# A change to a kernel

A Trainium2 kernel in raw Bass. Each change is traced through the code before it is run; then its result is given, and at the end why.

## The inputs

From the reference program:

~~~python
kernel_name = 'mk_conv_preact_d2_conv_nchw512_r4_e65bf3'
~~~

The reference program's inputs, by name, type and shape:

~~~text
x: float32 [32, 128, 56, 56]
L0_conv_w_offset: float32 [3, 1, 3]
L0_conv_w_deform: float32 [1, 1, 3]
L0_conv_b_deform: float32 [1]
L1_conv_k1_w: float32 [64, 128]
L1_conv_k1_b: float32 [64]
L1_conv_k1_g: float32 [64]
L1_conv_k1_be: float32 [64]
L1_conv_k1_m: float32 [64]
L1_conv_k1_v: float32 [64]
L1_conv_k2_w: float32 [64, 64]
L1_conv_k2_b: float32 [64]
L1_conv_k2_g: float32 [64]
L1_conv_k2_be: float32 [64]
L1_conv_k2_m: float32 [64]
L1_conv_k2_v: float32 [64]
L1_conv_q1_w: float32 [64, 128]
L1_conv_q1_b: float32 [64]
L1_conv_q1_g: float32 [64]
L1_conv_q1_be: float32 [64]
L1_conv_q1_m: float32 [64]
L1_conv_q1_v: float32 [64]
L1_conv_q2_w: float32 [64, 64]
L1_conv_q2_b: float32 [64]
L1_conv_q2_g: float32 [64]
L1_conv_q2_be: float32 [64]
L1_conv_q2_m: float32 [64]
L1_conv_q2_v: float32 [64]
L1_conv_v_w: float32 [64, 128]
L1_conv_v_b: float32 [64]
L1_conv_w_w: float32 [128, 64]
L1_conv_w_b: float32 [128]
~~~

## The kernel

This version passes the check below. Parts that the changes do not touch are left out, as marked.

~~~python
from contextlib import ExitStack
import concourse.bass as bass
from concourse import mybir
F32 = mybir.dt.float32
F32R = mybir.dt.float32r
I32 = mybir.dt.int32
ALU = mybir.AluOpType
ACT = mybir.ActivationFunctionType
AX = mybir.AxisListType
P = 128
NIMG = 32
ROUND = 4
ROUNDS = (NIMG - 4) // ROUND
H = W = 56
HALO = 4
HD = 64
GN = 4
EPS = 1e-5
NEG = -1e30
LN3 = 1.0986122886681098
TAPS = 3
UNITS = 7
STRIPS = 7
SIDE = 8
UPIX = SIDE * SIDE
SPIX = UNITS * UPIX
CHUNKS = 7
BLOCKS = 8
COLUMNS = 7
PROWS = H + 2 * HALO
BPIX = PROWS * SIDE
PAIRS = 4
KEYS = 4 * UPIX
TILES = 25
BATCH = 448
RAWPIX = H * W
RAWS = 4
RING = 5
EPAIRS = (TILES + 1) // 2
ESTRIPS = 4
SCALE, TRANSPOSE, CONTEXT, FINAL = 1, 3, 5, 6
G_SLOT = [-10, -6, -3, 1, 5, 8, 11]
RELU_FIRST = (0, 3)
QUERIES_LATER = (0, 2, 3, 6)
X1_SLOT = [-3, 2, 3, 9, 10, 14, 17]
V_SLOT = [-8, -7, -4, -1, 4, 7, 10]
CH = dict(aggr=12, p1=12, c1=13, d1=14, p3=15, c3=19, d4=20, a4=21, p4=21, d6=25,
          a6=25, d7=26, p7=26, c4=28, d9=28, p11=31, pw=32, c6=36, d13=37)
FIRST_UP = (3, 3, 2)
CH_OF = {0: dict(CH, d6=22), 1: dict(CH, d6=29, a6=29, d7=30, p7=30, c4=31, d9=31, p11=33, pw=34)}
STATS_1 = {4: (0,), 5: (1,), 6: (2,), 8: (3,), 10: (4,), 12: (5, 6)}
STATS = {-3: (0,), 2: (1,), 4: (2,), 6: (3,), 8: (4,), 10: (5,), 11: (6,)}
LOAD = 19
STORE = 13
PIECES = 4
AWAKE = {CH["c3"]: 9, CH["c4"]: 5}
CHAIN_READS = ((2, "d1"), (4, "d4"), (13, "d9"), (15, "d13"))
N_DG, N_PG, N_CG, N_AG = 15, 32, 4, 4
def half_tile(h):
    return divmod(h, UNITS)
def last_tile(s):
    return (UNITS * s + UNITS - 1) // 2
def special(t):
    return t < TILES - 1 and half_tile(2 * t)[0] != half_tile(2 * t + 1)[0]
# ... lines 65 to 78 left out
def outside(t):
    return beyond(2 * t) + ("lower",) + beyond(2 * t + 1)
KINDS = []
# ... lines 82 to 84 left out
class Image:
    def __init__(self, offset, register=None):
        self.offset, self.register = offset, register
    def __add__(self, n):
        return Image(self.offset + n, self.register)
    def exists(self):
        return self.register is not None or 0 <= self.offset < NIMG
    def parity(self):
        return self.offset % 2
    def index(self):
        return self.offset if self.register is None else self.register * ROUND + self.offset
class Event:
    def __init__(self, sem, per, step=1):
        self.sem, self.per, self.step = sem, per, step
        self.before, self.here = 0, 0
    def next(self, n=1):
        self.here += n
        return self.sem
    def count(self, m, k):
        return max(0, m.offset // self.step * self.per + k - self.before)
    def end_part(self, rounds):
        self.before += self.here * rounds
        self.here = 0
def g_slots(m):
    return [at - (FIRST_UP[g] if m.offset == 0 and g < len(FIRST_UP) else 0) for g, at in enumerate(G_SLOT)]
def ch(m):
    return CH_OF.get(m.offset, CH)
def lagged(n, t, lag):
    return (n, t - lag) if t >= lag else (n + -1, t - lag + TILES)
def slots(first, last, drain=0, register=None):
    for o in range(first, last + 1):
        for t in range(TILES):
            yield Image(o, register), t
    for t in range(drain):
        yield Image(last + 1, register), t
def build(nc, x, par, w1, w2, wv, wo, bo, bv, wg, out):
    with ExitStack() as ctx:
        def sb(name, shape, dt=F32):
            return ctx.enter_context(nc.sbuf_tensor(name, shape, dt))
        def sem(name):
            return ctx.enter_context(nc.semaphore(name))
        ident = sb("ident", [P, P])
        ones = sb("ones", [P, P])
        group_avg = sb("group_avg", [P, P])
# ... lines 129 to 140 left out
        within = sb("within", [P, 2, 16])
        cells = sb("cells", [P, 4, KEYS])
        mask = sb("mask", [P, 2, 2, SIDE, SIDE])
        keep = sb("keep", [P, len(KINDS), KEYS])
        par_s = sb("par_s", [P, 2, 5])
        bn_s = sb("bn_s", [P, 2])
# ... lines 147 to 158 left out
        woT = sb("woT", [P, P])
        wvoT = sb("wvoT", [P, P])
        bv_row = sb("bv_row", [P, P])
        wobv = sb("wobv", [P, P])
        raw = sb("raw", [P, RAWS, RAWPIX])
        xb = sb("xb", [P, PAIRS, CHUNKS, 2, UPIX])
        w1x = sb("w1x", [P, 2, P])
        b1x = sb("b1x", [P, 2])
        hid = sb("hid", [P, SPIX])
        qq = sb("qq", [P, TILES, P])
        kk = sb("kk", [P, BLOCKS, BPIX])
        ksp = sb("ksp", [P, 3, 2, 2 * UPIX])
        v = sb("v", [P, STRIPS, CHUNKS, P])
        v_last = sb("v_last", [P, 4, P])
        e = sb("e", [P, RING, KEYS])
        zmin = sb("zmin", [P, RING])
        zs = sb("zs", [P, RING])
        rz = sb("rz", [P, RING])
        eT = sb("eT", [P, ESTRIPS * UNITS * 2 * UPIX])
        stats = sb("stats", [P, UNITS, 6])
        spread_s = sb("spread_s", [P, GN])
        of_x = sb("of_x", [P, 2 + GN])
        of_x1 = sb("of_x1", [P, 2 + GN])
        in_x = sb("in_x", [P, 2 + GN])
        in_x1 = sb("in_x1", [P, 2 + GN])
        squares = sb("squares", [P, GN])
        g1 = sb("g1", [P, 48])
        hats = sb("hats", [P, TAPS, 2, P])
        hat_sum = sb("hat_sum", [P, P])
        diag = sb("diag", [P, P])
        pooled_row = sb("pooled_row", [P, P])
        junk = sb("junk", [P, P])
        ps_s = [ctx.enter_context(nc.psum_tensor(f"ps_s{i}", [P, 512], F32)) for i in range(2)]
        ps_t = [ctx.enter_context(nc.psum_tensor(f"ps_t{i}", [P, 512], F32)) for i in range(2)]
        ps_o = [ctx.enter_context(nc.psum_tensor(f"ps_o{i}", [P, 512], F32)) for i in range(2)]
        ps_p = ctx.enter_context(nc.psum_tensor("ps_p", [P, 512], F32))
        ps_v = ctx.enter_context(nc.psum_tensor("ps_v", [P, 512], F32))
        def strip_of(m, s):
            return raw[:, m.offset % RAWS, :].rearrange(
                "p (r c) -> p r c", c=W)[:, :, SIDE * s:SIDE * (s + 1)]
        in_par, in_w = sem("in_par"), sem("in_w")
        g_const = sem("g_const")
        g_bn = sem("g_bn")
        v_bn = sem("v_bn")
        in_wg = sem("in_wg")
        x_piece = [sem(f"x_piece{i}") for i in range(PIECES - 1)]
        g_zs = sem("g_zs")
        v_mask = sem("v_mask")
        a_zero = sem("a_zero")
        v_zero = sem("v_zero")
        v_w = sem("v_w")
        t_w = sem("t_w")
        t_vo = sem("t_vo")
        v_tab = sem("v_tab")
        a_hats = sem("a_hats")
        g_keep = sem("g_keep")
        N_ID = 2
        N_IOTA = N_ID + 1 + 4
        N_BAND = N_IOTA + 3 + 4
        events = []
        def event(name, per, step=1):
            events.append(Event(sem(name), per, step))
            return events[-1]
        x_in = [event("x_in0", 16, 2), event("x_in1", 16, 2)]
        stored = [event("stored0", 16, 2), event("stored1", 16, 2)]
        s_done = event("s_done", TILES)
        z_done = event("z_done", TILES)
        e_done = event("e_done", TILES)
        rz_done = event("rz_done", TILES)
        n_done = event("n_done", TILES)
        t_done = event("t_done", TILES)
        eT_done = event("eT_done", EPAIRS)
        c_done = event("c_done", TILES)
        o_done = event("o_done", STRIPS)
        h_ps = event("h_ps", STRIPS)
        h_done = event("h_done", STRIPS)
        qk_ps = event("qk_ps", STRIPS)
        q_done = event("q_done", STRIPS)
        k_done = event("k_done", STRIPS)
        k_copied = [event("k_copied0", 16 * 10), event("k_copied1", 16 * 3)]
        v_ps = event("v_ps", COLUMNS)
        v_done = event("v_done", COLUMNS)
        v_copied = event("v_copied", 16 * 10)
        xb_done = event("xb_done", COLUMNS)
        x1_done = event("x1_done", STRIPS)
        bs_done = event("bs_done", UNITS)
        dg, pg, cg, ag = event("dg", N_DG), event("pg", N_PG), event("cg", N_CG), event("ag", N_AG)
        K_COPIES = [1, 1, 3, 1, 3, 1, 3]
        def copies(g):
            return 16 * sum(K_COPIES[i] for i in range(g % 2, g + 1, 2))
        def items_at(n, t):
            for m, rel in ((n, t), (n + 1, t - TILES)):
                if m.exists():
                    yield m, rel
        def chain_at(n, t):
            for m, rel in ((n + 1, t + TILES), (n + 2, t), (n + 3, t - TILES)):
                if m.exists():
                    yield m, rel
        D, SQ, VE, R, T0, ROOT, POS, ZS, EX, RG, SQ1, VE1, R1, BM, M1G = (
            0, 1, 2, 3, 4, 5, 6, 9, 10, 12, 15, 16, 17, 18, 20)
        MEAN, VAR, APART = 0, 1, 2
        X_A, X_B, Y_A, Y_B = 24, 28, 32, 36
        def col(c, n=1):
            return g1[:, c:c + n]
        def moment(a, c, n=1):
            return a[:, c:c + n]
        def images(first, last, drain=0, register=None):
            with nc.Block() as block:
                @block.sync
                def _(sp):
                    sp.dma_start(par_s[:], par.rearrange("p (a b) -> p a b", a=2)).then_inc(in_par, 16)
                    sp.dma_start(wg_s[:], wg.partition_broadcast(P)).then_inc(in_wg, 16)
                    def load(m):
                        sp.wait_ge(stored[m.parity()].sem, stored[m.parity()].count(m + -4, 16))
                        sp.wait_ge(x_in[m.parity()].sem, x_in[m.parity()].count(m + -2, 16))
                        if m.offset == 0:
                            for i in range(PIECES):
                                pixels = slice(2 * BATCH * i, min(2 * BATCH * (i + 1), RAWPIX))
                                sp.dma_start(raw[:, 0, pixels], x[m.index(), :, pixels]).then_inc(
                                    x_piece[i] if i < PIECES - 1 else x_in[0].next(16), 16)
                            return
                        if m.offset == 1:
                            sp.wait_ge(in_w, 7 * 16)
                        sp.dma_start(raw[:, m.offset % RAWS, :],
                                     x[m.index(), :, :]).then_inc(x_in[m.parity()].next(16), 16)
                    def store(m):
                        sp.wait_ge(o_done.sem, o_done.count(m, STRIPS))
                        sp.dma_start(out[m.index(), :, :],
                                     raw[:, m.offset % RAWS, :]
                                     ).then_inc(stored[m.parity()].next(16), 16)
                    def keys(m, g):
                        copied = k_copied[g % 2]
                        sp.wait_ge(k_done.sem, k_done.count(m, g + 1))
                        sp.wait_ge(copied.sem, copied.count(m, copies(g - 2) if g >= 2 else 0))
                        blocks = slice(g, g + 1 if g < STRIPS - 1 else g + 2)
                        sp.dma_start(kk[HD:P, blocks, 0:BPIX - UPIX],
                                     kk[0:HD, blocks, UPIX:BPIX]).then_inc(copied.next(16), 16)
                        if g >= 2 and g % 2 == 0:
                            s = g - 2
                            sp.dma_start(ksp[0:HD, s // 2, :, :],
                                         kk[0:HD, s:s + 2, BPIX - 2 * UPIX:BPIX]).then_inc(copied.next(16), 16)
                            sp.dma_start(ksp[HD:P, s // 2, :, :],
                                         kk[0:HD, s + 1:s + 3, 0:2 * UPIX]).then_inc(copied.next(16), 16)
                    def values(m, s):
                        sp.wait_ge(v_done.sem, v_done.count(m, min(s + 3, COLUMNS)))
                        sp.wait_ge(v_copied.sem, v_copied.count(m, 32 * (s // 2)))
                        sp.dma_start(v[0:HD, s, :, :], v[HD:P, s - 1, :, :]).then_inc(v_copied.next(16), 16)
                        if s < STRIPS - 2:
                            sp.dma_start(v[HD:P, s, :, :], v[0:HD, s + 1, :, :]).then_inc(v_copied.next(16), 16)
                            return
                        for to in (v[HD:P, s, :, :], v[0:HD, s + 1, :, :]):
                            sp.dma_start(to[:, 0:CHUNKS:2, :], v_last[0:HD, :, :]).then_inc(v_copied.next(16), 16)
                            sp.dma_start(to[:, 1:CHUNKS:2, :], v_last[HD:P, 0:CHUNKS // 2, :]
                                         ).then_inc(v_copied.next(16), 16)
                        sp.dma_start(v[HD:P, s + 1, :, :], v[0:HD, 0, :, :]).then_inc(v_copied.next(16), 16)
                    def slot(n, t):
                        if t == (LOAD if n.offset != -1 else 0) and (n + 3).exists():
                            load(n + 3)
                        for m, rel in items_at(n, t):
                            for g, at in enumerate(g_slots(m)):
                                if rel == at + 2:
                                    keys(m, g)
                            for s in (1, 3, 5):
                                if rel == V_SLOT[min(s + 2, COLUMNS - 1)] + 1:
                                    values(m, s)
                        if t == (STORE if n.exists() else FINAL) and (n + -1).exists():
                            store(n + -1)
                    for n, t in slots(first, last, drain, register):
                        slot(n, t)
                    for transfers in x_in + stored + k_copied + [v_copied]:
                        sp.wait_ge(transfers.sem, transfers.here)
                @block.tensor
                def _(pe):
                    def scores(n, t):
                        s, u = half_tile(2 * t)
                        if special(t):
                            pe.wait_ge(k_copied[0].sem, k_copied[0].count(n, copies(s + 2)))
                            pe.wait_ge(q_done.sem, q_done.count(n, s + 2))
                            window = ksp[:, s // 2, :, :]
                        else:
                            if u < 2:
                                g = min(s + 1, STRIPS - 1)
                                pe.wait_ge(k_copied[g % 2].sem, k_copied[g % 2].count(n, copies(g)))
                                pe.wait_ge(k_copied[(g - 1) % 2].sem, k_copied[(g - 1) % 2].count(n, copies(g - 1)))
                                pe.wait_ge(q_done.sem, q_done.count(n, s + 1))
                            window = kk[:, s:s + 2, UPIX * u:UPIX * (u + 2)]
                        i = (TILES * n.parity() + t) % 2
                        pe.wait_ge(z_done.sem, z_done.count(n, t - 1))
                        nc.tensor.matmul(ps_s[i][:, 0:KEYS].rearrange("p (s h k) -> p h s k", s=2, h=2), qq[:, t, :],
                                         window.rearrange("p h (s k) -> p h s k", s=2),
                                         start=True, stop=True).then_inc(s_done.next(), 1)
                    def transposed(n, t):
                        j = t // 2
                        o = ps_t[(EPAIRS * n.parity() + j) % 2]
                        pe.wait_ge(n_done.sem, n_done.count(n, t + 1))
                        if t % 2 == 0:
                            pe.wait_ge(eT_done.sem, eT_done.count(n, j - 1))
                        base = KEYS * (t % 2)
                        for i in range(2):
                            last = nc.tensor.transpose(
                                o[:, base:base + KEYS].rearrange("p (a s k) -> p s a k", a=2, s=2)[:, i],
                                e[:, t % RING, P * i:P * (i + 1)], ident[:])
                        last.then_inc(t_done.next(), 1)
                    def context(n, t):
                        pe.wait_ge(eT_done.sem, eT_done.count(n, t // 2 + 1))
                        for h in (2 * t, 2 * t + 1):
                            s, u = half_tile(h)
                            if s == STRIPS:
                                continue
                            if u == 0:
                                continue
                            if u == 1:
                                pe.wait_ge(o_done.sem, o_done.count(n, s - 1))
                                if s in (0, 2, 4):
                                    pe.wait_ge(v_done.sem, v_done.count(n, s + 2))
                                else:
                                    pe.wait_ge(v_copied.sem, v_copied.count(n, {1: 32, 3: 64, 5: 160, 6: 160}[s]))
                            o = ps_o[(STRIPS * n.parity() + s) % 2]
                            base = 2 * UNITS * (s % ESTRIPS)
                            last = nc.tensor.matmul(o[:, UPIX * (u - 1):UPIX * (u + 1)], v[:, s, u, :],
                                                    eT[:, UPIX * (base + 2 * u - 1):UPIX * (base + 2 * u + 1)],
                                                    start=(u == 1), stop=False, skip_group_check=True)
                            if u == UNITS - 1:
                                rim = eT[:, UPIX * base:UPIX * (base + 2 * UNITS)].rearrange("p (n k) -> p n k", k=UPIX)
                                last = nc.tensor.matmul(
                                    o[:, 0:SPIX].rearrange("p (n k) -> p n k", k=UPIX)[:, 0:UNITS:UNITS - 1, :],
                                    v[:, s, 0, :], rim[:, 0:2 * UNITS:2 * UNITS - 1, :], start=False, stop=True,
                                    skip_group_check=True)
                        last.then_inc(c_done.next(), 1)
                    def hidden(m, g):
                        if g == 0:
                            pe.wait_ge(pg.sem, pg.count(m, 32))
                        pe.wait_ge(q_done.sem, q_done.count(m, g))
                        pe.wait_ge(k_done.sem, k_done.count(m, g))
                        nc.tensor.matmul(ps_p[:, 0:SPIX].rearrange("p (r c) -> p r c", c=SIDE), w1x[:, m.parity(), :],
                                         strip_of(m, g), start=True, stop=True).then_inc(h_ps.next(), 1)
                    def query_and_key(m, g):
                        pe.wait_ge(h_done.sem, h_done.count(m, g + 1))
                        nc.tensor.matmul(ps_p[:, 0:SPIX], w2T[:], hid[:], start=True,
                                         stop=True).then_inc(qk_ps.next(), 1)
                    def values(m, b):
                        i = b // 2
                        pe.wait_ge(v_done.sem, v_done.count(m, b))
                        pe.wait_ge(xb_done.sem, xb_done.count(m, min(2 * i + 2, COLUMNS)))
                        held = [k for k, at in CHAIN_READS if ch(m + 2)[at] <= V_SLOT[b]]
                        if held and (m + 2).exists():
                            pe.wait_ge(dg.sem, dg.count(m + 2, max(held)))
                        if (m + 1).exists():
                            held = [k for k, at in CHAIN_READS if ch(m + 1)[at] <= V_SLOT[b] + TILES]
                            pe.wait_ge(dg.sem, dg.count(m + 1, max(held, default=0)))
                        held = [k for k, at in CHAIN_READS if ch(m)[at] <= V_SLOT[b] + 2 * TILES]
                        pe.wait_ge(dg.sem, dg.count(m, max(held)))
                        for j in range(4 if b % 2 == 0 else CHUNKS - 4):
                            pixels = xb[:, i, 4 * (b % 2) + j, :, :].rearrange("p h k -> p (h k)")
                            last = nc.tensor.matmul(ps_v[:, P * j:P * (j + 1)], pixels,
                                                    wvoT[:], start=True, stop=True)
                        last.then_inc(v_ps.next(), 1)
                    def chain(m, at):
                        if at in (ch(m)["c1"], ch(m)["c3"], ch(m)["c4"], ch(m)["c6"]):
                            banks = sum(v_at <= at - TILES for v_at in V_SLOT)
                            if banks:
                                pe.wait_ge(v_done.sem, v_done.count(m + -1, banks))
                            else:
                                banks = sum(v_at <= at for v_at in V_SLOT)
                                pe.wait_ge(v_done.sem, v_done.count(m + -2, banks))
                        if at == ch(m)["c1"]:
                            pe.wait_ge(g_const, N_BAND)
                            pe.wait_ge(dg.sem, dg.count(m, 1))
                            pe.wait_ge(pg.sem, pg.count(m, 1))
                            nc.tensor.matmul(ps_v[:, 0:2 + GN], group_avg[:], of_x[:], start=True,
                                             stop=True).then_inc(cg.next(), 1)
                        if at == ch(m)["c3"]:
                            pe.wait_ge(pg.sem, pg.count(m, 8))
                            nc.tensor.matmul(ps_v[:, 8:8 + P], ones[:], diag[:], start=True, stop=True).then_inc(cg.next(), 1)
                        if at == ch(m)["c4"]:
                            pe.wait_ge(pg.sem, pg.count(m, 21))
                            nc.tensor.matmul(ps_v[:, 0:2 + GN], group_avg[:], of_x1[:], start=True,
                                             stop=True).then_inc(cg.next(), 1)
                        if at == ch(m)["c6"]:
                            pe.wait_ge(pg.sem, pg.count(m, 31))
                            nc.tensor.matmul(ps_v[:, 0:1], w1T[:], col(Y_B + m.parity()), start=True,
                                             stop=True).then_inc(cg.next(), 1)
                    def tables(t):
                        if t == CH["c1"] + 1:
                            pe.wait_ge(g_const, N_ID)
                            pe.wait_ge(v_w, 3)
                            nc.tensor.transpose(ps_p[:, 0:P], w1_s[:], ident[:])
                            nc.tensor.transpose(ps_p[:, P:2 * P], w2_s[:], ident[:])
                            nc.tensor.transpose(ps_p[:, 2 * P:3 * P], wo_s[:], ident[:]).then_inc(t_w, 1)
                        if t == CH["c1"] + 3:
                            pe.wait_ge(v_tab, 3)
                            pe.wait_ge(dg.sem, dg.count(Image(0), 2))
                            nc.tensor.matmul(ps_v[:, 0:P], wv_s[0:HD, :], woT[0:HD, :], start=True, stop=True)
                            nc.tensor.matmul(ps_v[:, P:2 * P], bv_row[0:HD, :], woT[0:HD, :], start=True,
                                             stop=True).then_inc(t_vo, 1)
                        if t == CH["c3"]:
                            pe.wait_ge(v_tab, 5)
                    def awake(count):
                        for _ in range(count):
                            nc.tensor.matmul(ps_s[0][:, 0:TAPS * P], ident[:], band[:].rearrange("p a b -> p (a b)"),
                                             start=True, stop=True)
                    def slot(n, t):
                        if n.offset == first + 1:
                            tables(t)
                        if n.exists():
                            scores(n, t)
                        m, k = lagged(n, t, TRANSPOSE)
                        if m.exists():
                            transposed(m, k)
                        for m, rel in items_at(n, t):
                            for g, at in enumerate(g_slots(m)):
                                if rel == at:
                                    hidden(m, g)
                            if rel in V_SLOT:
                                values(m, V_SLOT.index(rel))
                        m, k = lagged(n, t, CONTEXT)
                        if m.exists():
                            context(m, k)
                        for m, rel in items_at(n, t):
                            for g, at in enumerate(g_slots(m)):
                                if rel == at + 1:
                                    query_and_key(m, g)
                        for m, at in chain_at(n, t):
                            chain(m, at)
                            if m.offset == 0 and at in AWAKE:
                                awake(AWAKE[at])
                    for n, t in slots(first, last, drain, register):
                        slot(n, t)
                @block.scalar
                def _(act):
                    act.wait_ge(v_zero, 2)
                    for s, d in ((w1_s[:], w1), (w2_s[0:HD, 0:HD], w2[0:HD, :]), (w2_s[HD:P, HD:P], w2[HD:P, :]),
                                 (wo_s[:], wo), (bv_s[:], bv), (wv_s[:], wv), (bo_s[:], bo)):
                        act.dma_start(s, d).then_inc(in_w, 16)
                    for to in (qq[:].rearrange("p a b -> p (a b)"), kk[:].rearrange("p a b -> p (a b)"),
                               xb[:, PAIRS - 1, CHUNKS // 2, 1, :]):
                        nc.scalar.activation(to, zero[:].to_broadcast([P, to.shape[1]]),
                                             ACT.Copy).then_inc(a_zero, 1)
                    act.wait_ge(g_zs, 1)
                    act.wait_ge(a_zero, 2)
                    def exponentials(n, t):
                        i = t % RING
                        act.wait_ge(z_done.sem, z_done.count(n, t + 1))
                        act.wait_ge(rz_done.sem, rz_done.count(n, t + 1 - RING))
                        nc.scalar.activation(e[:, i, :], e[:, i, :], ACT.Exp, bias=zmin[:, i:i + 1], scale=-1.0,
                                             accum_out=zs[:, i:i + 1]).then_inc(e_done.next(), 1)
                    def copy(n, j):
                        last = min(2 * j + 1, TILES - 1)
                        act.wait_ge(t_done.sem, t_done.count(n, last + 1))
                        h = 4 * j
                        s = half_tile(h)[0]
                        if s >= ESTRIPS:
                            act.wait_ge(c_done.sem, c_done.count(n, 2 * j + 2 - ESTRIPS * UNITS // 2))
                        else:
                            act.wait_ge(c_done.sem, c_done.count(n + -1, min(TILES, 2 * j + 2 + ESTRIPS * UNITS // 2)))
                        base = 2 * UPIX * (h % (ESTRIPS * UNITS))
                        size = 4 * 2 * UPIX if last == 2 * j + 1 else 2 * UPIX
                        nc.scalar.activation(eT[:, base:base + size], ps_t[(EPAIRS * n.parity() + j) % 2][:, 0:size],
                                             ACT.Copy).then_inc(eT_done.next(), 1)
                    def hidden(m, g):
                        act.wait_ge(h_ps.sem, h_ps.count(m, g + 1))
                        if g == 0:
                            act.wait_ge(dg.sem, dg.count(m, 15))
                        act.wait_ge(qk_ps.sem, qk_ps.count(m, g))
                        nc.scalar.activation(hid[:], ps_p[:, 0:SPIX], ACT.Relu,
                                             bias=b1x[:, m.parity():m.parity() + 1]).then_inc(h_done.next(), 1)
                    def queries(m, g):
                        act.wait_ge(qk_ps.sem, qk_ps.count(m, g + 1))
                        act.wait_ge(s_done.sem, s_done.count(m + -1, last_tile(g) + 1))
                        src = ps_p[0:HD, 0:SPIX].rearrange("p (u k) -> p u k", k=UPIX)
                        first = UNITS * g // 2
                        for b in range(2):
                            units = range((b + g) % 2, UNITS, 2)
                            at = (UNITS * g + units[0]) // 2
                            last = nc.scalar.activation(
                                qq[HD * b:HD * (b + 1), at:at + len(units), UPIX * b:UPIX * (b + 1)],
                                src[:, units[0]:UNITS:2, :], ACT.Relu, bias=bn_t[0:HD, 1:2])
                        last.then_inc(q_done.next(), 1)
                    def keys(m, g):
                        act.wait_ge(qk_ps.sem, qk_ps.count(m, g + 1))
                        act.wait_ge(s_done.sem, s_done.count(m + -1, last_tile(min(g + 1, STRIPS - 1)) + 1))
                        a = kk[0:HD, g, HALO * SIDE + HALO:HALO * SIDE + HALO + 1]
                        to = bass.AP(a.tensor, a.offset, [list(a.ap[0]), [BPIX - HALO, 2], [SIDE, H], [1, HALO]])
                        src = ps_p[HD:P, 0:SPIX].rearrange("p (r h c) -> p h r c", h=2, c=HALO)
                        nc.scalar.activation(to, src, ACT.Relu, bias=bn_t[HD:P, 1:2]).then_inc(k_done.next(), 1)
                    def slot(n, t):
                        m, k = lagged(n, t, TRANSPOSE)
                        if m.exists() and (k % 2 == 1 or k == TILES - 1):
                            copy(m, k // 2)
                        for m, rel in items_at(n, t):
                            for g in RELU_FIRST:
                                if rel == g_slots(m)[g]:
                                    hidden(m, g)
                        if n.exists():
                            exponentials(n, t)
                        for m, rel in items_at(n, t):
                            for g, at in enumerate(g_slots(m)):
                                if rel == at and g not in RELU_FIRST:
                                    hidden(m, g)
                                if rel == at + 1:
                                    keys(m, g)
                                if rel == at + (2 if g in QUERIES_LATER else 1):
                                    queries(m, g)
                        for m, at in chain_at(n, t):
                            if at == ch(m)["a4"]:
                                act.wait_ge(dg.sem, dg.count(m, 9))
                                act.wait_ge(pg.sem, pg.count((m + -1), 15))
                                for k in range(TAPS):
                                    nc.scalar.activation(hats[:, k, 0, :], iota_f[:], ACT.Abs, bias=col(POS + k),
                                                         scale=-1.0).then_inc(ag.next(), 1)
                                for k in range(TAPS) if m.offset == 0 else ():
                                    act.wait_ge(ag.sem, ag.count(m, k + 1))
                                    nc.scalar.activation(hats[:, k, 1, :], hats[:, k, 0, :], ACT.Relu, bias=ones[:, 0:1],
                                                         scale=-1.0).then_inc(a_hats, 1)
                            if at == ch(m)["a6"]:
                                act.wait_ge(dg.sem, dg.count(m, 10))
                                nc.scalar.activation(col(EX), col(ZS), ACT.Exp, bias=nbd[:, 0:1],
                                                     scale=-1.0).then_inc(ag.next(), 1)
                    for n, t in slots(first, last, drain, register):
                        slot(n, t)
                @block.gpsimd
                def _(gp):
                    n = [0]
                    def done(instruction):
                        n[0] += 1
                        instruction.then_inc(g_const, 1)
                        gp.wait_ge(g_const, n[0])
                    done(gp.memset(ident[:], 0.0))
                    done(gp.affine_select(out=ident[:], in_=ident[:], compare_op=ALU.not_equal, fill=1.0,
                                          base=0, pattern=[[-1, P]], channel_multiplier=1))
                    done(gp.memset(ones[:], 1.0))
                    gp.wait_ge(in_par, 16)
# ... lines 591 to 593 left out
                    gp.tensor_tensor(bn_w[:, 1, :], bn_w[:, 0, :], mhalf[:], ALU.pow).then_inc(g_bn, 1)
                    done(gp.iota(iota_i[:], pattern=[[1, P]], base=0, channel_multiplier=0))
                    done(gp.tensor_copy(iota_f[:], iota_i[:]))
                    done(gp.iota(base_i[:], pattern=[[1, TAPS]], base=-1, channel_multiplier=1))
                    done(gp.tensor_copy(base_f[:], base_i[:]))
                    g3 = group_avg[:].rearrange("p (a b) -> p a b", b=GN)
                    done(gp.memset(group_avg[:], 1.0 / GN))
                    done(gp.affine_select(out=g3, in_=g3, compare_op=ALU.is_ge, fill=0.0, base=0,
                                          pattern=[[-GN, P // GN], [0, GN]], channel_multiplier=1))
                    done(gp.affine_select(out=g3, in_=g3, compare_op=ALU.is_ge, fill=0.0, base=GN - 1,
                                          pattern=[[GN, P // GN], [0, GN]], channel_multiplier=-1))
                    done(gp.memset(band[:], 0.0))
                    for j in range(TAPS):
                        done(gp.affine_select(out=band[:, j, :], in_=band[:, j, :], compare_op=ALU.not_equal,
                                              fill=1.0, base=1 - j, pattern=[[-1, P]], channel_multiplier=1))
                    assert n[0] == N_BAND
                    gp.memset(zs[:], 1.0).then_inc(g_zs, 1)
# ... lines 611 to 625 left out
                    def chain(m, at):
                        def steps(first, *instructions):
                            for i, make in enumerate(instructions):
                                gp.wait_ge(pg.sem, pg.count(m, first + i))
                                make().then_inc(pg.next(), 1)
                        def rsqrt(to, ve, t):
                            return (lambda: gp.tensor_tensor(to, ve, mhalf[:, 0:1], ALU.pow),
                                    lambda: gp.tensor_scalar(t, to, to, ve, ALU.mult, ALU.mult),
                                    lambda: gp.tensor_scalar(t, t, -0.5, 1.5, ALU.mult, ALU.add),
                                    lambda: gp.tensor_tensor(to, to, t, ALU.mult))
                        def variance(to, square, of):
                            return lambda: gp.tensor_scalar(to, square, moment(of, VAR), EPS, ALU.add, ALU.add)
# ... lines 638 to 643 left out
                        if at == ch(m)["p3"]:
                            gp.wait_ge(dg.sem, dg.count(m, 3))
                            steps(1, variance(col(VE), col(SQ), in_x),
                                  lambda: gp.tensor_tensor(col(D), moment(of_x, MEAN), moment(in_x, MEAN), ALU.subtract),
                                  *rsqrt(col(R), col(VE), col(T0)),
                                  lambda: gp.tensor_scalar(diag[:], ident[:], col(D), col(R), ALU.mult, ALU.mult),
                                  lambda: gp.tensor_tensor(col(ROOT), col(VE), col(R), ALU.mult))
                        if at == ch(m)["p4"] and m.offset == 0:
# ... lines 652 to 654 left out
                            def tap(k):
                                far, hat = hats[:, k, 0, :], hats[:, k, 1, :]
                                return (lambda: gp.tensor_scalar(hat, far, -1.0, 1.0, ALU.mult, ALU.add),
                                        lambda: gp.tensor_scalar(hat, hat, 0.0, wg_s[:, 9 + k:10 + k], ALU.max, ALU.mult))
# ... lines 659 to 688 left out
                    def shifted(m, s):
                        gp.wait_ge(h_ps.sem, h_ps.count(m, s + 1))
                        gp.wait_ge(xb_done.sem, xb_done.count(m, min(s + 2, COLUMNS)))
                        to = strip_of(m, s)
                        gp.tensor_scalar(to, to, col(X_A + m.offset % RAWS), col(X_B + m.parity()), ALU.mult,
                                         ALU.add).then_inc(x1_done.next(), 1)
                    def spread(m, b):
                        i, half = divmod(b, 2)
                        if b == 0:
                            gp.wait_ge(pg.sem, pg.count(m, 31))
                            gp.wait_ge(x_in[m.parity()].sem, x_in[m.parity()].count(m, 16))
                            if m.offset == 0:
                                for piece in x_piece:
                                    gp.wait_ge(piece, 16)
                        gp.wait_ge(v_ps.sem, v_ps.count(m + -1, min(2 * i + 2, COLUMNS)))
                        rows = raw[:, m.offset % RAWS, :].rearrange("p (r c) -> p r c", c=W)
                        if b == COLUMNS - 1:
# ... lines 706 to 713 left out
                        for cs, at in parts:
                            for k, rs, src in ((0, slice(0, HALO), rows[:, H - HALO:H, at]),
# ... lines 716 to 718 left out
                                last = gp.tensor_scalar(to[:, k, rs, cs], src, col(Y_A + m.parity()),
                                                        col(Y_B + m.parity()), ALU.mult, ALU.add)
                        last.then_inc(xb_done.next(), 1)
                    def slot(n, t):
                        for m, at in chain_at(n, t):
                            chain(m, at)
                        if n.offset == first + 1 and t == CH["p3"] + 1:
                            borders()
                        for m, rel in items_at(n, t):
                            for b in range(COLUMNS):
                                if rel == V_SLOT[b // 2 * 2] - 6 + b % 2:
                                    spread(m, b)
                            if rel in X1_SLOT:
                                shifted(m, X1_SLOT.index(rel))
# ... lines 733 to 735 left out
                def _(dve):
# ... lines 737 to 741 left out
                    def bn(instruction):
                        made_so_far[0] += 1
                        instruction.then_inc(v_bn, 1)
                        dve.wait_ge(v_bn, made_so_far[0])
# ... lines 746 to 760 left out
                    def made(instruction):
                        mask_steps[0] += 1
                        instruction.then_inc(v_mask, 1)
                        dve.wait_ge(v_mask, mask_steps[0])
# ... lines 765 to 788 left out
                        def cross(k, a, op):
                            for i in range(2):
                                rows = a[:, 0, SIDE * i:SIDE * (i + 1)].unsqueeze(1).unsqueeze(3).to_broadcast(outer)
                                columns = a[:, 1, :].rearrange("p (h c) -> p h c", h=2).unsqueeze(2).to_broadcast(outer)
                                to = cells[:, k, P * i:P * (i + 1)].rearrange("p (h r c) -> p h r c", h=2, r=SIDE)
                                nc.vector.tensor_tensor(to, rows, columns, op).then_inc(v_mask, 1)
                                mask_steps[0] += 1
# ... lines 796 to 799 left out
                    def mask_table():
                        dve.wait_ge(v_mask, mask_steps[0])
                        made(nc.vector.tensor_tensor(cells[:, 1, :], cells[:, 1, :], cells[:, 2, :], ALU.max))
                        made(nc.vector.tensor_tensor(cells[:, 0, :], cells[:, 0, :], cells[:, 1, :], ALU.mult))
                        made(nc.vector.tensor_scalar(cells[:, 0, :], cells[:, 0, :], -NEG, NEG, ALU.mult, ALU.add))
                        made(nc.vector.scalar_tensor_tensor(mask[:].rearrange("p a b c d -> p (a b c d)"),
                                                            cells[:, 3, :], LN3, cells[:, 0, :], ALU.mult, ALU.add))
# ... lines 807 to 836 left out
                    def masked(n, t):
                        i = t % RING
                        dve.wait_ge(s_done.sem, s_done.count(n, t + 1))
                        dve.wait_ge(t_done.sem, t_done.count(n, t + 1 - RING))
                        dve.wait_ge(e_done.sem, e_done.count(n, t + 1 - RING))
                        nc.vector.tensor_tensor_reduce(
                            e[:, i, :], ps_s[(TILES * n.parity() + t) % 2][:, 0:KEYS],
                            mask[:].rearrange("p s h a b -> p (s h a b)"), scale=-1.0, scalar=3e38,
                            op0=ALU.add, op1=ALU.min, accum_out=zmin[:, i:i + 1]).then_inc(z_done.next(), 1)
                    def reciprocals(n, t):
                        i = t % RING
                        dve.wait_ge(e_done.sem, e_done.count(n, t + 1))
                        nc.vector.reciprocal(rz[:, i:i + 1], zs[:, i:i + 1]).then_inc(rz_done.next(), 1)
                    def scaled(n, t):
                        i = t % RING
                        dve.wait_ge(rz_done.sem, rz_done.count(n, t + 1))
                        if outside(t) not in KINDS:
                            nc.vector.tensor_scalar(e[:, i, :], e[:, i, :], rz[:, i:i + 1], None,
                                                    ALU.mult).then_inc(n_done.next(), 1)
                        else:
                            nc.vector.scalar_tensor_tensor(e[:, i, :], e[:, i, :], rz[:, i:i + 1],
                                                           keep[:, KINDS.index(outside(t)), :],
                                                           ALU.mult, ALU.mult).then_inc(n_done.next(), 1)
                    def final(n, s):
                        dve.wait_ge(c_done.sem, c_done.count(n, last_tile(s) + 1))
                        dve.wait_ge(x1_done.sem, x1_done.count(n, s + 1))
                        to = strip_of(n, s)
                        nc.vector.tensor_tensor(
                            to, to, ps_o[(STRIPS * n.parity() + s) % 2][:, 0:SPIX].rearrange("p (r c) -> p r c", c=SIDE),
                            ALU.add).then_inc(o_done.next(), 1)
                    def values(m, b):
                        i = b // 2
                        dve.wait_ge(v_ps.sem, v_ps.count(m, b + 1))
                        if b == 0:
                            dve.wait_ge(v_copied.sem, v_copied.count(m + -1, 160))
                        if b % 2 == 0:
                            dve.wait_ge(c_done.sem, c_done.count(m + -1, last_tile(min(2 * i + 1, STRIPS - 1)) + 1))
                        first, last = 4 * (b % 2), min(CHUNKS, 4 * (b % 2) + 4)
                        to = v[:, 2 * i, first:last, :] if b < COLUMNS - 1 else v_last[:]
                        nc.vector.tensor_tensor(to, ps_v[:, 0:P * (last - first)].rearrange("p (a b) -> p a b", b=P),
                                                wobv[:].unsqueeze(1).to_broadcast([P, last - first, P]),
                                                ALU.add).then_inc(v_done.next(), 1)
                    def chain(m, at):
                        def step(k, instruction):
                            instruction.then_inc(dg.next(), 1)
                            dve.wait_ge(dg.sem, dg.count(m, k))
                        for u in (STATS_1 if m.offset == 1 else STATS).get(at, ()):
                            if u == (2 * (PIECES - 1) if m.offset == 0 else 0):
                                dve.wait_ge(x_in[m.parity()].sem, x_in[m.parity()].count(m, 16))
                            if u == 0:
                                dve.wait_ge(dg.sem, dg.count(m + -1, 1))
# ... lines 888 to 892 left out
                        if at == ch(m)["aggr"]:
                            dve.wait_ge(bs_done.sem, bs_done.count(m, UNITS))
                            dve.wait_ge(dg.sem, dg.count(m, 0))
                            step(1, nc.vector.bn_aggr(moment(of_x, MEAN, 2), stats[:].rearrange("p a b -> p (a b)")))
# ... lines 897 to 912 left out
                        if at == ch(m)["p4"] and m.offset == 0:
# ... lines 914 to 917 left out
                            for k in range(1, TAPS):
                                dve.wait_ge(a_hats, k + 1)
                                dve.wait_ge(pg.sem, pg.count(m, 9 + k))
                                nc.vector.scalar_tensor_tensor(hat_sum[:], hats[:, k, 1, :], wg_s[:, 9 + k:10 + k],
                                                               hat_sum[:], ALU.mult, ALU.add
                                                               ).then_inc(pg.sem, 1 if k < TAPS - 1 else 6)
                        if at == ch(m)["d6"]:
                            dve.wait_ge(pg.sem, pg.count(m, 17))
# ... lines 926 to 943 left out
                    def slot(n, t):
                        if n.offset == first + 1:
                            tables(t)
                        if n.offset == -1 and t == CH["d7"] - TILES + 1:
                            crosses()
                        if n.offset == -1 and t == CH["d13"] - TILES + 2:
                            mask_table()
                        if n.exists():
                            masked(n, t)
                        m, k = lagged(n, t, SCALE)
                        if m.exists():
                            reciprocals(m, k)
                            scaled(m, k)
                        for m, at in chain_at(n, t):
                            chain(m, at)
                        m, k = lagged(n, t, FINAL)
                        if m.exists():
                            for s in range(STRIPS):
                                if k == last_tile(s):
                                    final(m, s)
                        for m, rel in items_at(n, t):
                            if rel in V_SLOT:
                                values(m, V_SLOT.index(rel))
# ... lines 967 to 969 left out
def kernel(**inputs):
# ... lines 971 to 976 left out
    def stacked(top, bottom, layer):
        return _np.stack([_np.concatenate([a[f"{top}{layer}_{p}"], a[f"{bottom}{layer}_{p}"]])
                          for p in ("b", "g", "be", "m", "v")], axis=1)
# ... lines 980 to 992 left out
    args = [nc.dram_tensor(k, t.shape, _mybir.dt.from_np(t.dtype), kind="ExternalInput").ap()
            for k, t in arrays.items()]
    args.append(nc.dram_tensor("out_0_dram", (NIMG, P, H * W), _mybir.dt.float32, kind="ExternalOutput").ap())
# ... lines 996 to 999 left out
~~~

## The check

Each version is built for the chip and then run in the instruction-level simulator with its race detector on. The run must end, and the outputs must be finite and agree with the reference within bounds. A version can fail by a data race, a semaphore race, a deadlock, NaN or inf, wrong values, a read of memory that it has not written, or a refusal by the build. The simulator fills memory that was never written with NaN and refuses most reads of bytes that still belong to an earlier tile. The race detector takes semaphore waits and drains, with what follows from them, as order. Queue order serves between TensorE's matmuls and transposes, except in the row-tile case below; on another engine it does not order a compute instruction's write after an earlier compute instruction's read, whatever the distance. It also counts as data races, when nothing orders them, two engines on one PSUM bank and 32-partition quadrant, reads included; two matmuls from different row tiles of one tiling mode into one bank and quadrant; and two Pool instructions in which different Q7 cores both read or both write the same 16 partitions, the cores being counted from each operand's start partition. A wait on an engine's compute instruction covers its earlier compute instructions. Most reads of SBUF or PSUM bytes last written under another tensor's name are refused, padding included.

## Change 1, to the kernel above

~~~diff
--- before.py
+++ after.py
@@ -189,7 +189,7 @@
         pooled_row = sb("pooled_row", [P, P])
         junk = sb("junk", [P, P])
         ps_s = [ctx.enter_context(nc.psum_tensor(f"ps_s{i}", [P, 512], F32)) for i in range(2)]
-        ps_t = [ctx.enter_context(nc.psum_tensor(f"ps_t{i}", [P, 512], F32)) for i in range(2)]
+        ps_t = ctx.enter_context(nc.psum_tensor("ps_t", [P, 2, KEYS], F32))
         ps_o = [ctx.enter_context(nc.psum_tensor(f"ps_o{i}", [P, 512], F32)) for i in range(2)]
         ps_p = ctx.enter_context(nc.psum_tensor("ps_p", [P, 512], F32))
         ps_v = ctx.enter_context(nc.psum_tensor("ps_v", [P, 512], F32))
@@ -227,7 +227,7 @@
         rz_done = event("rz_done", TILES)
         n_done = event("n_done", TILES)
         t_done = event("t_done", TILES)
-        eT_done = event("eT_done", EPAIRS)
+        eT_done = event("eT_done", TILES)
         c_done = event("c_done", TILES)
         o_done = event("o_done", STRIPS)
         h_ps = event("h_ps", STRIPS)
@@ -348,19 +348,14 @@
                                          window.rearrange("p h (s k) -> p h s k", s=2),
                                          start=True, stop=True).then_inc(s_done.next(), 1)
                     def transposed(n, t):
-                        j = t // 2
-                        o = ps_t[(EPAIRS * n.parity() + j) % 2]
+                        o = ps_t[:, (TILES * n.parity() + t) % 2, :].rearrange("p (a s k) -> p s a k", a=2, s=2)
                         pe.wait_ge(n_done.sem, n_done.count(n, t + 1))
-                        if t % 2 == 0:
-                            pe.wait_ge(eT_done.sem, eT_done.count(n, j - 1))
-                        base = KEYS * (t % 2)
+                        pe.wait_ge(eT_done.sem, eT_done.count(n, t - 1))
                         for i in range(2):
-                            last = nc.tensor.transpose(
-                                o[:, base:base + KEYS].rearrange("p (a s k) -> p s a k", a=2, s=2)[:, i],
-                                e[:, t % RING, P * i:P * (i + 1)], ident[:])
+                            last = nc.tensor.transpose(o[:, i], e[:, t % RING, P * i:P * (i + 1)], ident[:])
                         last.then_inc(t_done.next(), 1)
                     def context(n, t):
-                        pe.wait_ge(eT_done.sem, eT_done.count(n, t // 2 + 1))
+                        pe.wait_ge(eT_done.sem, eT_done.count(n, t + 1))
                         for h in (2 * t, 2 * t + 1):
                             s, u = half_tile(h)
                             if s == STRIPS:
@@ -502,18 +497,16 @@
                         act.wait_ge(rz_done.sem, rz_done.count(n, t + 1 - RING))
                         nc.scalar.activation(e[:, i, :], e[:, i, :], ACT.Exp, bias=zmin[:, i:i + 1], scale=-1.0,
                                              accum_out=zs[:, i:i + 1]).then_inc(e_done.next(), 1)
-                    def copy(n, j):
-                        last = min(2 * j + 1, TILES - 1)
-                        act.wait_ge(t_done.sem, t_done.count(n, last + 1))
-                        h = 4 * j
-                        s = half_tile(h)[0]
-                        if s >= ESTRIPS:
-                            act.wait_ge(c_done.sem, c_done.count(n, 2 * j + 2 - ESTRIPS * UNITS // 2))
+                    def copy(n, t):
+                        act.wait_ge(t_done.sem, t_done.count(n, t + 1))
+                        h = 2 * t
+                        if half_tile(h + 1)[0] >= ESTRIPS:
+                            act.wait_ge(c_done.sem, c_done.count(n, t + 1 - ESTRIPS * UNITS // 2))
                         else:
-                            act.wait_ge(c_done.sem, c_done.count(n + -1, min(TILES, 2 * j + 2 + ESTRIPS * UNITS // 2)))
+                            act.wait_ge(c_done.sem, c_done.count(n + -1, min(TILES, t + 1 + ESTRIPS * UNITS // 2)))
                         base = 2 * UPIX * (h % (ESTRIPS * UNITS))
-                        size = 4 * 2 * UPIX if last == 2 * j + 1 else 2 * UPIX
-                        nc.scalar.activation(eT[:, base:base + size], ps_t[(EPAIRS * n.parity() + j) % 2][:, 0:size],
+                        size = 4 * UPIX if t < TILES - 1 else 2 * UPIX
+                        nc.scalar.activation(eT[:, base:base + size], ps_t[:, (TILES * n.parity() + t) % 2, 0:size],
                                              ACT.Copy).then_inc(eT_done.next(), 1)
                     def hidden(m, g):
                         act.wait_ge(h_ps.sem, h_ps.count(m, g + 1))
@@ -543,8 +536,8 @@
                         nc.scalar.activation(to, src, ACT.Relu, bias=bn_t[HD:P, 1:2]).then_inc(k_done.next(), 1)
                     def slot(n, t):
                         m, k = lagged(n, t, TRANSPOSE)
-                        if m.exists() and (k % 2 == 1 or k == TILES - 1):
-                            copy(m, k // 2)
+                        if m.exists():
+                            copy(m, k)
                         for m, rel in items_at(n, t):
                             for g in RELU_FIRST:
                                 if rel == g_slots(m)[g]:
~~~

### Trace

1. The diff, hunk by hunk.
- Hunk 1: `ps_t` goes from two tensors `[P, 512]` F32 to one tensor `[P, 2, KEYS]` F32. Touches PSUM banks.
- Hunk 2: `eT_done` counts `TILES` (25) per image instead of `EPAIRS` (13).
- Hunk 3: TensorE `transposed` writes `ps_t[:, (TILES * parity + t) % 2, :]` and waits on `eT_done.count(n, t - 1)` for every tile. `context` waits on `eT_done.count(n, t + 1)`.
- Hunk 4: ScalarE `copy` takes a tile `t` instead of a pair `j`, with new `t_done` and `c_done` counts, `base`, `size` and source.
- Hunk 5: ScalarE `slot` calls `copy(m, k)` in every slot.

2. Geometry of the new tensor. `UPIX = 64`, `KEYS = 4 * 64 = 256`. One half is 256 × 4 = 1024 bytes per partition, and the tensor is 2048 bytes. The Trainium skill, page "PSUM — Partial Sum Buffer", gives a bank as 2 KiB, 512 fp32 values. The two `ps_s` tensors allocated before it take 2048 bytes each, so `ps_t` fills exactly one bank, with half 0 at bytes 0 to 1023 and half 1 at bytes 1024 to 2047. Before the change each `ps_t[i]` had a bank to itself. PSUM use drops from 8 banks to 7, so space is no obstacle.

3. Shapes and legality. `ps_t[:, x, :]` is `[P, 256]`; the rearrange with `a=2, s=2` gives k = 64, and `o[:, i]` is `[P, 2, 64]`, 128 elements, matching the 128 partitions of `e[:, t % RING, P * i:P * (i + 1)]`. The output is fp32 in PSUM, written by TensorE, on all 128 partitions. The ScalarE read `ps_t[:, x, 0:size]` has `size` 256, or 128 for t = 24, inside the half. For t = 24 columns 0 to 127 are `a = 0`, `s = 0` and `s = 1`, written by the two transposes i = 0 and i = 1. Every operand is legal, and each column read is first written under the name `ps_t`.

4. Counts of `eT_done`. `copy` runs once per tile, 25 increments per image, equal to `per = TILES`. `context(n, t)` waits for 25·n + t + 1, the copies of tiles 0 to t. The matmul for unit u reads `eT` blocks `base + 2u - 1` and `base + 2u`, that is the second block of half-tile h − 1 and the first of half-tile h, both in tiles at or below t. The rim matmul at u = 6 reads blocks of the same strip. The wait covers these reads.

5. Placement in `eT`. The buffer holds 4 · 7 · 2 · 64 = 3584 columns. `base = 128 * (2t % 28)`: t = 0 gives 0, t = 13 gives 3328 (end 3584), t = 14 gives 0, t = 24 gives 128 · 20 = 2560 with size 128. The old pair j = 6 started at 128 · 24 = 3072 with 512 columns, covering tiles 12 and 13 at 3072 and 3328. The layout is unchanged and in bounds.

6. Overwrite of `eT` against `context`. `ESTRIPS * UNITS // 2 = 14`. For t ≥ 14 (h + 1 ≥ 29, strip ≥ 4) the wait is `c_done.count(n, t - 13)`, contexts 0 to t − 14. Could a later context still read the columns of tile t − 14? For t = 14 the columns hold half-tiles 0 and 1; `context(n, 1)` with u = 2 reads block 3, the second block of half-tile 1, and the rim in `context(n, 3)` reads block 0. The explicit wait covers only context 0. The other wait, `t_done.count(n, 15)`, is on the transposes of tile 14, issued in slot 17; contexts up to tile 11 stand earlier on TensorE (lag 5, slots up to 16). A wait on an engine's compute instruction covers its earlier compute instructions, so `act.wait_ge(t_done.sem, t_done.count(n, t + 1))` covers contexts up to t − 3. The last reader of tile t − 14 is at most four tiles later, t − 10. For t < 14 the same wait covers the previous image up to context 22 at t = 0, and the explicit wait `min(25, t + 15)` reaches 25 at t = 10, where the columns of tile 24 (2560) are rewritten. Strip 4 ends at tile 17, strip 5 at tile 20, strip 6 (columns from tile 7 on) at tile 24, covered through `t_done` from t = 2. This hazard closes.

7. Deadlock? `transposed(n, t)` in slot t + 3 needs copies 0 to t − 2, issued by slot t + 1. `copy(n, t)` in slot t + 3 needs the transposes of the same slot and contexts at most t − 14, or tile t + 14 of the previous image, issued long before. `context(n, t)` in slot t + 5 needs the copy of slot t + 3. The copy stands first in the ScalarE slot, the position the odd tiles already held, and TensorE issues only `scores` before `transposed` in that slot, which waits on `keys` and `queries` of earlier ScalarE slots. All new waits point to the same or earlier slots without a cycle.

8. Same-half reuse. Halves alternate with the global tile index: image 0, t = 24 gives half 0; image 1, t = 0 gives 25 % 2 = 1; image 1, t = 24 gives 49 % 2 = 1; image 2, t = 0 gives 0. `transposed(n, t)` rewrites the half of tile t − 2, and `eT_done.count(n, t - 1)` is exactly the copy of tile t − 2. By address this is ordered.

9. The other half, same bank. Is `transposed(n, t)` ordered against `copy(n, t - 1)`? Run image 0:
- t = 0, slot 3: `count(n, -1)` clamps to 0; TensorE writes half 0, `t_done` = 1. ScalarE `copy(0, 0)` waits `t_done ≥ 1` and reads half 0.
- t = 1, slot 4: TensorE waits `eT_done ≥ 0`, which asks nothing, and `n_done ≥ 2`; it writes half 1.

Does another wait supply the order? `n_done ≥ 2` comes from `scaled(0, 1)`, after `reciprocals(0, 1)`, after `exponentials(0, 1)` in ScalarE slot 1, which precedes `copy(0, 0)` in slot 3. `scores(0, 4)` in slot 4 waits `z_done ≥ 3`, `masked(0, 2)` in VectorE slot 2, also earlier than the copy. With `half_tile(8) = (1, 1)` it also waits on `q_done ≥ 2` and `k_copied` up to g = 1; for image 0 `g_slots` gives −13 and −9, so these come from slots before 0. None of `hidden`, `values`, `query_and_key` and `chain` issues anything in TensorE slot 3: `G_SLOT` g = 3 at 1 − 0, so `query_and_key` ran in slot 2. No wait between the two reaches the copy. So the ScalarE read of bytes 0 to 1023 and the TensorE write of bytes 1024 to 2047 are unordered, in one bank, on all four quadrants. The same pattern recurs for middle tiles and for t = 24 against the copy of tile 23.

10. In the old code `transposed` at even t waited for pair j − 2, the last user of that bank, and pair j − 1 was being copied from the other bank. The change keeps the lag of two but removes the second bank. The PSUM page warns that a different address in the same bank and quadrant still collides, and the detector counts two engines on one bank and quadrant as a data race.

11. Forecast. The build should accept the kernel, counts agree, `eT` is protected and no cycle exists. The loop code at lines 967 to 969 is left out and does not bear on this. The unordered pair of step 9, `copy(0, 0)` against `transposed(0, 1)`, lacks order on every schedule and arises in the first image, before any output is stored. The version is expected to fail with a PSUM bank data race on `ps_t`.

Verdict before the run: it fails with a data race (chance of passing: 4 in 100).

### Result

The version failed with a data race.

~~~text
PsumBankConflict: PSUM bank conflict (core 0): Activation READ(ps_t) and the earlier PE WRITE(ps_t) both use PSUM bank 2, partitions 0-31, and nothing orders them: the earlier instruction is PE instruction #56 and engine Activation is only synchronized with PE instructions through #53.
Prior Instruction I-1725 :  PE Matmult out=[dt.float32@ps_t_set+320:[[512, 128], [128, 2], [1, 64]]] in=[dt.float32@ident_set:[[128, 128], [1, 128]], dt.float32@e_set+384:[[1280, 128], [1, 128]]] start_tensor_calc=True stop_tensor_calc=True is_transpose=True tile_size=(128, 128) tile_position=(0, 0)  update:S[t_done]++1
Current Instruction I-13477 : ACT Activation wait:S[c_done]>=0 out=[dt.float32@eT_set:[[3584, 128], [1, 256]]] in=[dt.float32@ps_t_set:[[512, 128], [1, 256]], 0, 1, 0] func=ActivationFunctionType.Copy  update:S[eT_done]++1
~~~

## Trying a fix

Step 9 found this. Activation's READ(ps_t) at offset 0 is `copy(0, 0)`; PE instruction #56, writing `ps_t_set+320` in half 1, is the second transpose of `transposed(0, 1)`. Synchronization ends at #53, tile 0's transpose. TensorE must wait for the copy of tile t - 1.

~~~diff
--- before.py
+++ after.py
@@ -351,5 +351,5 @@
                         o = ps_t[:, (TILES * n.parity() + t) % 2, :].rearrange("p (a s k) -> p s a k", a=2, s=2)
                         pe.wait_ge(n_done.sem, n_done.count(n, t + 1))
-                        pe.wait_ge(eT_done.sem, eT_done.count(n, t - 1))
+                        pe.wait_ge(eT_done.sem, eT_done.count(n, t))
                         for i in range(2):
                             last = nc.tensor.transpose(o[:, i], e[:, t % RING, P * i:P * (i + 1)], ident[:])
~~~

The new count makes each pair of transposes follow the copy of the preceding tile, across the image boundary too, so the single bank passes strictly between TensorE and ScalarE. The awaited copy stands first in the preceding ScalarE slot and needs only older contexts, so no cycle appears. Tensor sizes and increments stay as they are. The remaining risk is a hidden second fault in the per-tile `eT` counts, which step 6 makes unlikely. Chance of passing: 92 in 100.

The patched version passed the check.

The run confirms that `eT_done.count(n, t)` closes the conflict and that the wait makes no cycle; no chip ran the patched version. The awaited copy needs more than the older contexts that the try names: it also waits for the transposes of its own tile, which stand earlier on TensorE, so there is still no cycle. The patch cures the fault: with one bank, that order is needed. It keeps every hunk but gives up the overlap of a tile's transposes with the preceding copy, so alternating halves no longer buys anything. No other printed place needs mending.

## Why change 1 failed

The deciding rule comes from the Trainium skill, "PSUM — Partial Sum Buffer": two engines on one bank and quadrant collide even at disjoint columns. In the original kernel consecutive pairs alternated between two full-bank tensors, so a wait that lagged two pairs was enough. By that page a chip is harmed too whenever the accesses overlap: `PSUM_COLLISION` and wrong data for the reader (not run).

The trace in hindsight. Step 9 decided it, resting on the bank arithmetic of step 2.

Step 9 has one false detail: in `scores(0, 4)` s = 1, so `g = min(s + 1, STRIPS - 1)` is 2 and the wait covers `k_copied` up to g = 2, not g = 1; `g_slots` gives −5 for g = 2 in image 0, so that copy also comes from a slot before 0 and the conclusion stands. Step 8 assumed that the unprinted loop keeps image parity.

The patched version keeps the waits of steps 4 and 6 and raises only the `eT_done` count in `transposed`, which step 7 had checked at t − 1. The check accepted them together.

To carry over. When two PSUM double buffers are folded into halves of one tensor, work out from the bytes per partition which banks they fall in. Where the halves share a 2 KiB bank on the same 32-partition quadrant, accesses by two different engines must be ordered even when they touch different halves. A wait that lags two uses does not give that order, so unless some other wait does, the TensorE write of one half races with the other engine's read of the other half.
